# A change to a kernel

A Trainium2 kernel in raw Bass. Each change is traced through the code before it is run; then its result is given, and at the end why.

## The inputs

From the reference program:

~~~python
kernel_name = 'mk_adj_resnorm_d2_adj_r2_0dbd99'
~~~

The reference program's inputs, by name, type and shape:

~~~text
x: float32 [128, 128, 128]
adj: float32 [128, 128]
L0_gnn_Wg0: float32 [128, 128]
L0_gnn_bg0: float32 [128]
L0_gnn_Wg1: float32 [128, 128]
L0_gnn_bg1: float32 [128]
L0_gnn_Wih: float32 [4, 512, 128]
L0_gnn_Whh: float32 [4, 512, 128]
L0_gnn_bih: float32 [4, 512]
L0_gnn_bhh: float32 [4, 512]
L1_gnn_Wq: float32 [128, 128]
L1_gnn_bq: float32 [128]
L1_gnn_Wk: float32 [128, 128]
L1_gnn_bk: float32 [128]
L1_gnn_Wv: float32 [128, 128]
L1_gnn_bv: float32 [128]
L1_gnn_Wo: float32 [128, 128]
L1_gnn_bo: float32 [128]
L1_gnn_alpha: float32 []
L1_gnn_gamma: float32 []
~~~

## The kernel

This version passes the check below. Parts that the changes do not touch are left out, as marked.

~~~python
from contextlib import ExitStack
import concourse.bass as bass
from concourse import mybir
F32 = mybir.dt.float32
F32R = mybir.dt.float32r
ALU = mybir.AluOpType
ACT = mybir.ActivationFunctionType
AX = mybir.AxisListType
NB, T, D = 128, 128, 128
GB, QB = 16, 4
NG, NQ = NB // GB, GB // QB
QW = QB * T
GW = GB * T
MAX_SKIP = 4
EPS = 1e-5
MASKED = -1e30
SCALE = float(D) ** -0.5
GI, GF, GG, GO = range(4)
STEPS = ([(1, 0, 0), (4, 0, 0), (1, 1, 0), (4, 0, 1), (1, 2, 0), (4, 0, 2), (1, 3, 0), (4, 0, 3)]
         + [(2, c, s) for s in range(2) for c in range(2)]
         + [(3, c, s) for s in range(3) for c in range(2)])
NCHUNK = {1: 4, 2: 2, 3: 2, 4: 1}
NSTEP = len(STEPS)
FILL = [
# ... lines 25 to 43 left out
START = [
# ... lines 45 to 52 left out
DRAIN = [
# ... lines 54 to 72 left out
END = [
# ... lines 74 to 83 left out
LOOP_FIRST, LOOP_ROUNDS = 3, 2
def fill(it):
    return {-1: START, NG: DRAIN, NG + 1: END}.get(it, FILL)
def order(it):
    return [job for slot in fill(it) for job in slot]
EARLY, LATE = range(2)
ACT_PARTS = {"AGG1": [("hi", 0, LATE)], "PROJ1": [("hi", 1, EARLY)], "AGG2": [("hi", 0, LATE)],
# ... lines 91 to 94 left out
DVE_PARTS = {"AGG1": [("lo", 0, LATE)], "PROJ1": [("sum", 0, LATE), ("lo", 1, EARLY)],
# ... lines 96 to 99 left out
POOL_PARTS = {"AGG1": [("split", -3, LATE)], "LN1": [("norm", 0, LATE)], "KQ": [("prepare", 0, LATE)],
              "SCORE": [("norm", 1, LATE)], "OUT": [("norm", 0, LATE)]}
SP_PARTS = {"AGG1": [("load", -4, LATE)], "OUT": [("load", 1, LATE), ("store", 2, LATE)]}
def due(parts, it, k, when=LATE):
    found = []
    for later in range(3, -5, -1):
        step, wrap = (k - later) % NSTEP, -((k - later) // NSTEP)
        slots = fill(it - wrap if isinstance(it, int) else None)
        first = sum(len(slot) for slot in slots[:step])
        for n, (stage, _, _) in enumerate(slots[step]):
            found += [(first + n, wrap, part) for part, steps, at in parts.get(stage, [])
                      if steps == later and at == when]
    return found
def graph_resnorm_kernel(nc, x, adj, Wg0, bg0, Wg1, bg1, Wih, Whh, bih, bhh,
                         Wq, bq, Wk, bk, Wv, bv, Wo, bo, alpha, gamma, out):
    with ExitStack() as ctx:
        def sb(name, cols, dt=F32, rows=128):
            return ctx.enter_context(nc.sbuf_tensor(name, [rows, cols], dt))
        def sem(name):
            return ctx.enter_context(nc.semaphore(name))
        def quad(ap):
            return ap.rearrange("p (b t) -> p b t", b=QB)
        def spread(ap):
            return ap.unsqueeze(1).to_broadcast([128, QB, 128])
        gate_bank = [ctx.enter_context(nc.psum_tensor(f"gate_bank{i}", [128, 512], F32)) for i in range(4)]
        side_bank = [ctx.enter_context(nc.psum_tensor(f"side_bank{i}", [128, 512], F32)) for i in range(4)]
        ident = sb("ident", 128)
# ... lines 127 to 141 left out
        minus_half = sb("minus_half", 8)
# ... lines 143 to 145 left out
        neg_half = sb("neg_half", 4)
# ... lines 147 to 155 left out
        final = [sb(f"final{n}", GW) for n in range(2)]
# ... lines 157 to 160 left out
        x1 = sb("x1", GW)
        stats1 = sb("stats1", NQ * QB * 6)
        stats2 = sb("stats2", NQ * QB * 6)
        moments = sb("moments", 8 * 4)
        factors1 = sb("factors1", NQ * 2 * QB)
        factors2 = sb("factors2", NQ * 2 * QB)
# ... lines 167 to 178 left out
        refined = sb("refined", QW)
        refined_parts = [sb(f"refined_{h}", QW, F32R) for h in ("hi", "lo")]
        y2 = [sb(f"y2_{n}", QW) for n in range(NQ)]
        const_loaded = sem("const_loaded")
        lstm_loaded = sem("lstm_loaded")
        setup_pe = sem("setup_pe")
        weights_transposed = sem("weights_transposed")
        weights_hi = sem("weights_hi")
        weights_lo = sem("weights_lo")
        setup_dve = sem("setup_dve")
        setup_pool = sem("setup_pool")
        xg_loaded = [sem(f"xg_loaded{q}") for q in range(NQ)]
        x1_loaded = [sem(f"x1_loaded{q}") for q in range(NQ)]
        y2_stored = [sem(f"y2_stored{q}") for q in range(NQ)]
        gate_ready = [sem(f"gate_ready{i}") for i in range(4)]
# ... lines 194 to 210 left out
        y1_factors = sem("y1_factors")
        y2_factors = sem("y2_factors")
        x1_ready = sem("x1_ready")
# ... lines 214 to 222 left out
        y2_ready = sem("y2_ready")
        def f32(ap):
            return ap.bitcast(F32)
        def wait(eng, s, value):
            if not isinstance(value, int) or value > 0:
                eng.wait_ge(s, value)
        def nth(group, q):
            return group * NQ + (q + 1)
        def counted(it, f):
            if isinstance(it, int):
                return f(it)
            first = f(LOOP_FIRST)
            rate = f(LOOP_FIRST + 1) - first
            assert all(f(LOOP_FIRST + n) == first + n * rate for n in range(2 * LOOP_ROUNDS))
            return it * rate + (first - LOOP_FIRST * rate)
        def quad_stats(stats, q, b):
            at = (q * QB + b) * 6
            return stats[:, at:at + 6]
        def bat(ap, b):
            return ap[:, b * 128:(b + 1) * 128]
        def entry(job):
            it, _, place, wrap = job
            return order(it - wrap if isinstance(it, int) else None)[place]
        def group_of(job):
            it, _, _, wrap = job
            return it - (wrap + entry(job)[2])
        def parity_of(job):
            _, parity, _, wrap = job
            return (parity - wrap - entry(job)[2]) % 2
        def in_range(group):
            return not isinstance(group, int) or 0 <= group < NG
        def present(job):
            return in_range(group_of(job))
        def find(job, stage, q, groups_back=0):
            it, parity, _, wrap = job
            behind = wrap + entry(job)[2] + groups_back
            for w in range(-1, 4):
                jobs = order(it - w if isinstance(it, int) else None)
                if (stage, q, behind - w) in jobs:
                    return it, parity, jobs.index((stage, q, behind - w)), w
            return None
        def jobs_before(it, place):
            return sum(1 for t in range(-1, it + 1) for n, (_, _, lag) in enumerate(order(t))
                       if 0 <= t - lag < NG and (t < it or n < place))
        def turn(job):
            it, _, place, wrap = job
            bank = jobs_before((it if isinstance(it, int) else LOOP_FIRST) - wrap, place) % 4
            return bank, counted(it, lambda t: jobs_before(t - wrap, place) // 4)
        def products_done(eng, job):
            bank, before = turn(job)
            wait(eng, side_ready[bank], before + 1)
        def bank_read(eng, job):
            bank, before = turn(job)
            wait(eng, side_read[bank], before + 1)
        def step_group(it, k):
            return it - (STEPS[k][0] == 4)
        def has_step(it, k):
            return in_range(step_group(it, k))
        def steps_before(it, k, kind=lambda step: True):
            return counted(it, lambda t: sum(
                1 for u in range(0, t + 1) for n, step in enumerate(STEPS)
                if kind(step) and has_step(u, n) and (u < t or n < k)))
        def is_split(step):
            return step != (4, 0, 3)
        def splits_before(it, k):
            return steps_before(it, k, is_split)
        def gate_uses(it, gate, k):
            return steps_before(it, k, lambda step: gate != GF or step[2] > 0)
        def lane(p, chunk):
            return {1: 0, 4: 1}.get(p, chunk)
        def cell_of(p, chunk):
            return packed(cell[:, lane(p, chunk) * 512:(lane(p, chunk) + 1) * 512], p)
        def window(tile, p, chunk, s):
            nb = GB // NCHUNK[p]
            nw = T // p
            return tile[:, chunk * nb * T:(chunk + 1) * nb * T].rearrange(
                "h (b t) -> h b t", b=nb)[:, :, s:s + p * (nw - 1) + 1:p]
        def packed(tile, p):
            nb = GB // NCHUNK[p]
            nw = T // p
            return tile[:, 0:nb * nw].rearrange("h (b w) -> h b w", b=nb)
        def gate_tile(it, k, gate):
            turn_of = steps_before(it if isinstance(it, int) else LOOP_FIRST, k) % 2
            at = (turn_of * 4 + gate) * 512
            return gates[:, at:at + 512]
        def w_index(p, gate):
            return (p - 1) * 4 + gate
        raw_ih, raw_hh = final[1], x1
        raw = gates
        raw_at = {n: raw[:, i * 128:(i + 1) * 128] for i, n in enumerate(
            ("adj", "Wq", "Wk", "Wv", "Wo", "Wg0", "Wg1", "bg0", "bg1", "bo"))}
        transposed = raw[:, 1280:1792]
        adjT_f, wqT, wkT, wvT = (transposed[:, i * 128:(i + 1) * 128] for i in range(4))
        bq_wide = raw[:, 1792:1920]
# ... lines 317 to 324 left out
        row_sum, parent, keep, row_const = (columns[:, i:i + 1] for i in range(5, 9))
        bih_rows = raw[0:16, 2816:2944]
        bhh_rows = raw[0:16, 2944:3072]
        N_CONST = 15
        (PE_TRANSPOSED, PE_FOLDED, PE_SHIFTS, PE_MIXT, PE_OUTBIAS) = range(1, 6)
        PE_BIAS = 6
        LSTM_JOBS = [("ih", 1), ("ih", 2), ("hh", 2), ("ih", 3), ("hh", 3), ("ih", 4), ("hh", 4)]
        GATE_PARTS = [(0, 2, 0.5), (2, 3, 1.0), (3, 4, 0.5)]
        DVE_TRANSPOSED, DVE_WIDE = 1, 4
        def lstm_scale(kind, p, s):
            return s if kind == "ih" and p == 1 else 0.5 * s
        def lstm_dst(kind, p, half_index):
            w, base = (wih, (p - 1) * 4) if kind == "ih" else (whh, (p - 2) * 4)
            return w[half_index][:, base * 128:(base + 4) * 128]
        DVE_AP = 9
        DVE_MIXT = 10
        DVE_SHIFT_ROWS = 11
        DVE_BIAS_ROWS = 12
        SETUP_DVE = 35
        def weights_due(it, k):
            if isinstance(it, int) and (it, k) == (-1, 4):
                return [0]
            return [k] if isinstance(it, int) and it == 0 and 1 <= k < len(LSTM_JOBS) else []
        block = ctx.enter_context(nc.Block())
        def iterations(eng, body):
            for it in range(-1, LOOP_FIRST):
                body(it, it % 2)
            with eng.Fori(0, LOOP_ROUNDS) as pair:
                body(pair * 2 + LOOP_FIRST, LOOP_FIRST % 2)
                body(pair * 2 + (LOOP_FIRST + 1), (LOOP_FIRST + 1) % 2)
            for it in range(LOOP_FIRST + 2 * LOOP_ROUNDS, NG + 2 + 1):
                body(it, it % 2)
        x_quads = x.rearrange("(n b) t d -> n t b d", b=QB)
        out_quads = out.rearrange("(n b) t d -> n t b d", b=QB)
        @block.sync
        def _(sp):
            def load_const(dst, src):
                sp.dma_start(dst, src).then_inc(const_loaded, 16)
            with nc.allow_non_contiguous_dma(reason="bias columns, 4 bytes each"):
                load_const(raw_at["adj"], adj)
                for name, w in (("Wq", Wq), ("Wk", Wk), ("Wv", Wv), ("Wo", Wo), ("Wg0", Wg0), ("Wg1", Wg1)):
                    load_const(raw_at[name], w)
                for name, b in (("bg0", bg0), ("bg1", bg1), ("bo", bo)):
                    load_const(raw_at[name], b.rearrange("(a d) -> a d", a=1).to_broadcast([128, 128]))
                for col, b in ((bq_col, bq), (bk_col, bk), (bv_col, bv)):
                    load_const(col, b.rearrange("(d a) -> d a", a=1))
                for col, b in ((alpha_col, alpha), (gamma_col, gamma)):
                    load_const(col, b.rearrange("(a d) -> a d", a=1).to_broadcast([128, 1]))
                for q in range(NQ):
                    sp.dma_start(quad(xg[:, q * QW:(q + 1) * QW]), x_quads[q]).then_inc(xg_loaded[q], 16)
                sp.dma_start(raw_ih[:].rearrange("r (g h) -> r g h", g=16),
                             Wih.rearrange("p (g r) h -> r (p g) h", g=4)).then_inc(lstm_loaded, 16)
                sp.dma_start(raw_hh[:].rearrange("r (g h) -> r g h", g=16),
                             Whh.rearrange("p (g r) h -> r (p g) h", g=4)).then_inc(lstm_loaded, 16)
                sp.dma_start(bih_rows, bih.rearrange("p (g h) -> (p g) h", g=4)).then_inc(lstm_loaded, 16)
                sp.dma_start(bhh_rows, bhh.rearrange("p (g h) -> (p g) h", g=4)).then_inc(lstm_loaded, 16)
            def body(it, parity):
                for k in range(NSTEP):
                    if isinstance(it, int) and (it, k) == (0, 12):
                        sp.wait_ge(weights_lo, 3 * len(LSTM_JOBS))
                        for q in range(NQ):
                            sp.dma_start(quad(x1[:, q * QW:(q + 1) * QW]), x_quads[q]).then_inc(x1_loaded[q], 16)
                    for place, wrap, part in due(SP_PARTS, it, k):
                        job = (it, parity, place, wrap)
                        stage, q, _ = entry(job)
                        g = group_of(job)
                        cols = slice(q * QW, (q + 1) * QW)
                        if not present(job):
                            continue
                        if stage == "AGG1":
                            if isinstance(g, int) and g == 0:
                                continue
                            wait(sp, x_split, nth(g - 1, q))
                            sp.dma_start(quad(xg[:, cols]), x_quads[g * NQ + q]).then_inc(xg_loaded[q], 16)
                        elif part == "load":
                            if not in_range(g + 1):
                                continue
                            bank_read(sp, job)
                            sp.dma_start(quad(x1[:, cols]), x_quads[(g + 1) * NQ + q]).then_inc(x1_loaded[q], 16)
                        else:
                            wait(sp, y2_ready, nth(g, q))
                            sp.dma_start(out_quads[g * NQ + q], quad(y2[q][:])).then_inc(y2_stored[q], 16)
            iterations(sp, body)
            for q in range(NQ):
                sp.wait_ge(y2_stored[q], 16 * NG)
        @block.gpsimd
        def _(pool):
            pool.memset(minus_half[:], -0.5).then_inc(setup_pool, 1)
            pool.memset(one[:], 1.0).then_inc(setup_pool, 1)
            pool.memset(inv_d[:], 1.0 / D).then_inc(setup_pool, 1)
            pool.memset(eps[:], EPS).then_inc(setup_pool, 1)
            pool.memset(neg_half[:], -0.5).then_inc(setup_pool, 1)
            pool.memset(ident[:], 0.0).then_inc(setup_pool, 1)
            pool.wait_ge(setup_pool, 6)
            pool.affine_select(out=ident[:], in_=ident[:], compare_op=ALU.not_equal, fill=1.0,
                               base=0, pattern=[[-1, 128]], channel_multiplier=1).then_inc(setup_pool, 1)
            chain_length = 5
            norms = [0]
            def body(it, parity):
                if isinstance(it, int) and it == LOOP_FIRST + 2 * LOOP_ROUNDS:
                    norms[0] += (LOOP_ROUNDS - 1) * 2 * 2 * NQ
                def step(ins, n):
                    ins.then_inc(pool_step, 1)
                    done = norms[0] * chain_length + n
                    if not isinstance(it, int):
                        done = it * (2 * NQ * chain_length) + (done - (LOOP_FIRST + (parity != LOOP_FIRST % 2)) * 2 * NQ * chain_length)
                    pool.wait_ge(pool_step, done)
                def norm_factors(stats, q, factors, ready):
                    st = stats[:, q * QB * 6:(q + 1) * QB * 6].rearrange("p (b s) -> p b s", s=6)
                    m = moments[:].rearrange("p (k b) -> p k b", b=QB)
                    pair = moments[:, 0:8].rearrange("p (k b) -> p b k", b=QB)
                    tt = pool.tensor_tensor
                    tt(m[:, 4], st[:, :, 2], st[:, :, 5], ALU.add)
                    step(tt(pair, st[:, :, 1:5:3], minus_half[:].rearrange("p (b k) -> p b k", b=QB), ALU.mult), 1)
                    tt(m[:, 5], m[:, 4], inv_d[:], ALU.mult)
                    tt(m[:, 2], m[:, 0], m[:, 1], ALU.add)
                    step(tt(m[:, 3], m[:, 0], m[:, 1], ALU.subtract), 2)
                    tt(m[:, 4], m[:, 5], eps[:], ALU.add)
                    step(tt(m[:, 6], m[:, 3], m[:, 3], ALU.mult), 3)
                    step(tt(m[:, 7], m[:, 4], m[:, 6], ALU.add), 4)
                    step(tt(factors[:, q * 8:q * 8 + 4], m[:, 7], neg_half[:], ALU.pow), 5)
                    tt(factors[:, q * 8 + 4:q * 8 + 8], m[:, 2], factors[:, q * 8:q * 8 + 4],
                       ALU.mult).then_inc(ready, 1)
                    norms[0] += 1
                def split_x(job, q):
                    g = group_of(job)
                    n = q % 2
                    src = xg[:, q * QW:(q + 1) * QW]
                    wait(pool, xg_loaded[q], 16 * (g + 1))
                    before = find(job, "AGG1", (q - 2) % NQ, int(q < 2))
                    if before and present(before):
                        bank_read(pool, before)
                    pool.tensor_tensor(xs[n][0][:], src, one[:].to_broadcast([128, QW]), ALU.mult).then_inc(x_hi, 1)
                    wait(pool, x_hi, nth(g, q))
                    pool.tensor_tensor(xs[n][1][:], src, f32(xs[n][0][:]), ALU.subtract).then_inc(x_split, 1)
                for k in range(NSTEP):
                    for place, wrap, part in due(POOL_PARTS, it, k):
# ... lines 462 to 464 left out
                        if not present(job):
                            continue
                        if stage == "AGG1":
                            split_x(job, q)
                        elif stage == "LN1":
                            wait(pool, y1_stats, nth(g, q))
                            norm_factors(stats1, q, factors1, y1_factors)
                        elif stage == "KQ":
                            src = x1[:, q * QW:(q + 1) * QW]
                            wait(pool, x1_ready, nth(g, q))
                            wait(pool, row_ready, nth(g, q) - 1)
                            pool.tensor_tensor(quad(row_product[:]), quad(src), spread(query_row[:]),
                                               ALU.mult).then_inc(row_product_ready, 1)
                            wait(pool, y2_stored[q], 16 * g)
                            pool.tensor_tensor(quad(y2[q][:]), quad(src), spread(out_bias[:]),
                                               ALU.add).then_inc(y2_base, 1)
                        elif stage == "SCORE":
                            wait(pool, exp_inverse, nth(g, q))
                            pool.tensor_tensor(quad(prob[:]), quad(expo[:]),
                                               exp_inv[:].unsqueeze(2).to_broadcast([128, QB, 128]),
                                               ALU.mult).then_inc(prob_ready, 1)
                        else:
                            wait(pool, y2_stats, nth(g, q))
                            norm_factors(stats2, q, factors2, y2_factors)
            iterations(pool, body)
        @block.scalar
        def _(act):
            def copy(dst, src, **kw):
                return act.activation(dst, src, ACT.Copy, **kw)
            def split_weights(j):
                kind, p = LSTM_JOBS[j]
                act.wait_ge(weights_transposed, j + 1)
                for a, b, s in GATE_PARTS:
                    copy(lstm_dst(kind, p, 0)[:, a * 128:b * 128], gate_bank[GF][:, a * 128:b * 128],
                         scale=lstm_scale(kind, p, s)).then_inc(weights_hi, 1)
            def side_part(job, part):
                stage, q, _ = entry(job)
                bank = side_bank[turn(job)[0]][:]
                g = group_of(job)
                h2 = [tile[:, q * QW:(q + 1) * QW] for tile in state[parity_of(job)]]
                done = act_hi.get(stage)
                if stage in ("AGG1", "AGG2", "XT", "VAL", "PT"):
                    dst = {"AGG1": agg1, "AGG2": agg2, "XT": x1T[q % 2], "VAL": value[q % 2], "PT": probT}[stage]
                    products_done(act, job)
                    copy(dst[0][:], bank).then_inc(done, 1)
                elif stage in ("LN1", "OUT"):
                    tile, factors, known, ready = (
                        (x1[:, q * QW:(q + 1) * QW], factors1, y1_factors, x1_ready) if stage == "LN1"
                        else (y2[q], factors2, y2_factors, y2_ready))
                    wait(act, known, nth(g, q))
                    for b in range(QB):
                        at = q * 8 + b
                        ins = act.activation(bat(tile, b), bat(tile, b), ACT.Identity,
                                             scale=factors[:, at:at + 1], bias=factors[:, at + 4:at + 5])
                    ins.then_inc(ready, 1)
                elif stage == "KQ" and part == "shift":
                    wait(act, row_product_ready, nth(g, q))
                    for b in range(QB):
                        ins = copy(bat(row_product, b), bat(row_product, b),
                                   accum_out=row_shift[:, q * QB + b:q * QB + b + 1])
                    ins.then_inc(row_ready, 1)
                elif stage == "KQ":
                    products_done(act, job)
                    act.activation(query[0][:], bank, ACT.Identity, bias=key_bias[:, 0:1]).then_inc(done, 1)
                elif stage in ("PROJ1", "PROJ2"):
                    bank_read(act, job)
                    src, dst = (sum1[:], h1[0][:]) if stage == "PROJ1" else (sum2[:], h2[0])
                    act.activation(dst, src, ACT.Relu).then_inc(done, 1)
                elif part == "exp":
                    wait(act, score_max, nth(g, q))
                    for b in range(QB):
                        ins = act.activation(bat(expo, b), bat(score, b), ACT.Exp, bias=neg_max[:, b:b + 1],
                                             accum_out=exp_sum[:, b:b + 1])
                    ins.then_inc(exp_ready, 1)
                else:
                    bank_read(act, job)
                    copy(refined_parts[0][:], refined[:]).then_inc(done, 1)
            def side_parts(it, parity, k, when):
                for place, wrap, part in due(ACT_PARTS, it, k, when):
                    if present((it, parity, place, wrap)):
                        side_part((it, parity, place, wrap), part)
            def body(it, parity):
                for k, (p, c, s) in enumerate(STEPS):
                    if has_step(it, k):
                        for gate in (GI, GG, GF, GO):
                            if gate == GF and s == 0:
                                continue
                            wait(act, gate_ready[gate], gate_uses(it, gate, k) + 1)
                            act.activation(packed(gate_tile(it, k, gate), p), packed(gate_bank[gate], p), ACT.Tanh,
                                           bias=gate_bias[:, w_index(p, gate):w_index(p, gate) + 1]
                                           ).then_inc(gate_read[gate], 1)
                    side_parts(it, parity, k, EARLY)
                    if has_step(it, k):
                        wait(act, cell_ready, steps_before(it, k) + 1)
                        act.activation(packed(cell_tanh, p), cell_of(p, c), ACT.Tanh, scale=0.5
                                       ).then_inc(cell_tanh_ready, 1)
                    side_parts(it, parity, k, LATE)
                    for j in weights_due(it, k):
                        split_weights(j)
            iterations(act, body)
        @block.vector
        def _(dve):
            count = [0]
            def done(ins):
                count[0] += 1
                ins.then_inc(setup_dve, 1)
            def own():
                dve.wait_ge(setup_dve, count[0])
            ts, tt, stt, cp = dve.tensor_scalar, dve.tensor_tensor, dve.scalar_tensor_tensor, dve.tensor_copy
            dve.wait_ge(const_loaded, 16 * N_CONST)
            dve.wait_ge(setup_pe, PE_TRANSPOSED)
            done(cp(transposed, side_bank[0][:]))
            done(cp(bq_wide, bq_col.to_broadcast([128, 128])))
# ... lines 578 to 625 left out
            done(ts(mask_bias[:], mask_bias[:], row_const, None, ALU.add))
            dve.wait_ge(setup_pe, PE_OUTBIAS)
            done(cp(out_bias[:], gate_bank[0][:, 0:128]))
            dve.wait_ge(setup_pe, PE_BIAS)
            done(ts(gate_bias[:], gate_bank[1][:, 0:16], 0.5, None, ALU.mult))
            own()
            done(cp(gate_bias[:, 2:16:4], gate_bank[1][:, 2:16:4]))
            assert count[0] == SETUP_DVE, count[0]
            def split_weights(j):
                kind, p = LSTM_JOBS[j]
                dve.wait_ge(weights_hi, 3 * (j + 1))
                for a, b, s in GATE_PARTS:
                    cols = slice(a * 128, b * 128)
                    stt(out=lstm_dst(kind, p, 1)[:, cols], in0=gate_bank[GF][:, cols],
                        scalar=lstm_scale(kind, p, s), in1=f32(lstm_dst(kind, p, 0)[:, cols]),
                        op0=ALU.mult, op1=ALU.subtract).then_inc(weights_lo, 1)
            def side_part(job, part):
                stage, q, _ = entry(job)
                number, _ = turn(job)
                bank = side_bank[number][:]
                read = side_read[number]
                g = group_of(job)
                h2 = [tile[:, q * QW:(q + 1) * QW] for tile in state[parity_of(job)]]
                if stage in ("AGG1", "AGG2", "XT", "VAL", "PT"):
                    dst = {"AGG1": agg1, "AGG2": agg2, "XT": x1T[q % 2], "VAL": value[q % 2], "PT": probT}[stage]
                    wait(dve, act_hi[stage], nth(g, q))
                    tt(dst[1][:], bank, f32(dst[0][:]), ALU.subtract).then_inc(read, 1)
                elif stage == "KQ":
                    wait(dve, act_hi[stage], nth(g, q))
                    stt(out=query[1][:], in0=bank, scalar=key_bias[:, 0:1], in1=f32(query[0][:]),
                        op0=ALU.add, op1=ALU.subtract).then_inc(read, 1)
                elif stage in ("PROJ1", "PROJ2"):
                    total, const = (sum1, bias1) if stage == "PROJ1" else (sum2, bias2)
                    if part == "sum":
                        if isinstance(g, int) and g == 0:
                            wait(dve, h1_split if stage == "PROJ1" else h2_split, nth(g, q) - 1)
                        products_done(dve, job)
                        tt(quad(total[:]), quad(bank), spread(const[:]), ALU.add).then_inc(read, 1)
# ... lines 664 to 720 left out
            def new_hidden(it, k, parity):
                p, c, s = STEPS[k]
                to = packed(gate_tile(it, k, GO), p)
                parity = (parity - (p == 4)) % 2
                kept = s == p - 1
                full = window(final[parity], p, c, s) if kept else packed(fresh, p)
                count = steps_before(it, k) + 1
                wait(dve, gate_read[GO], gate_uses(it, GO, k) + 1)
                wait(dve, cell_tanh_ready, count)
                stt(out=full, in0=to, scalar=1.0, in1=packed(cell_tanh, p), op0=ALU.add, op1=ALU.mult
                    ).then_inc(h_full, 1)
                if not is_split((p, c, s)):
                    return
                hi, lo = ((window(t, p, c, s) for t in state[parity]) if kept
                          else (packed(t, p) for t in hidden[lane(p, c)]))
                wait(dve, h_full, count)
                cp(hi, full).then_inc(h_hi, 1)
                wait(dve, h_hi, splits_before(it, k) + 1)
                tt(lo, full, f32(hi), ALU.subtract).then_inc(h_split, 1)
            def side_parts(it, parity, k, when):
                for place, wrap, part in due(DVE_PARTS, it, k, when):
                    if present((it, parity, place, wrap)):
                        side_part((it, parity, place, wrap), part)
            def body(it, parity):
                for k in range(NSTEP):
                    if has_step(it, k):
                        new_cell(it, k)
                    side_parts(it, parity, k, EARLY)
                    if has_step(it, k):
                        new_hidden(it, k, parity)
                    side_parts(it, parity, k, LATE)
                    for j in weights_due(it, k):
                        split_weights(j)
            iterations(dve, body)
        @block.tensor
        def _(pe):
            def mm(dst, lhsT, rhs, start, stop):
                return nc.tensor.matmul(dst, lhsT, rhs, start=start, stop=stop)
            pe.wait_ge(const_loaded, 16 * N_CONST)
            pe.wait_ge(setup_pool, 7)
            for i, name in enumerate(("adj", "Wq", "Wk", "Wv")):
                ins = nc.tensor.transpose(bat(side_bank[0], i), raw_at[name], ident[:])
            ins.then_inc(setup_pe, 1)
            pe.wait_ge(setup_dve, DVE_WIDE)
            mm(side_bank[3][:, 128:256], bk_wide, wqT, True, True)
            mm(side_bank[1][:, 0:128], adjT_f, raw_at["bg0"], True, True)
            mm(side_bank[1][:, 128:256], raw_at["bg1"], adjT_f, True, True)
            mm(side_bank[1][:, 256:384], wqT, wkT, True, True)
            mm(side_bank[1][:, 384:512], wvT, raw_at["Wo"], True, True).then_inc(setup_pe, 1)
            mm(side_bank[2][:, 0:128], bv_wide, raw_at["Wo"], True, True)
            mm(side_bank[2][:, 128:129], wkT, bq_col, True, True)
            mm(side_bank[2][:, 130:131], bq_wide, bk_col, True, True).then_inc(setup_pe, 1)
            pe.wait_ge(setup_dve, DVE_AP)
            nc.tensor.transpose(side_bank[3][:, 0:128], mixing, ident[:]).then_inc(setup_pe, 1)
            pe.wait_ge(setup_dve, DVE_SHIFT_ROWS)
            mm(gate_bank[0][:, 0:128], mixT_f, shift_rows, True, True).then_inc(setup_pe, 1)
            pe.wait_ge(setup_dve, DVE_BIAS_ROWS)
            nc.tensor.transpose(gate_bank[1][:, 0:16], bih_rows, ident[0:16, 0:16]).then_inc(setup_pe, 1)
            pe.wait_ge(setup_dve, SETUP_DVE)
            def transpose_weights(j):
                kind, p = LSTM_JOBS[j]
                if j > 0:
                    pe.wait_ge(weights_lo, 3 * j)
                src = raw_ih if kind == "ih" else raw_hh
                for gate in range(4):
                    ins = nc.tensor.transpose(bat(gate_bank[GF], gate), bat(src, w_index(p, gate)), ident[:])
                ins.then_inc(weights_transposed, 1)
            def three(dst, a, b, start, stop):
                mm(dst, a[0], b[0], start, False)
                mm(dst, a[0], b[1], False, False)
                return mm(dst, a[1], b[0], False, stop)
            def both(pair, cut):
                return [cut(t) for t in pair]
            def side_job(job):
                stage, q, _ = entry(job)
                number, before = turn(job)
                bank = side_bank[number]
                g = group_of(job)
                wait(pe, side_read[number], before)
                def per_batch(a, b_of):
                    for i in range(QB):
                        ins = three(bat(bank, i), both(a, lambda t: bat(t, i)), b_of(i), True, True)
                    return ins
                if stage == "AGG1":
                    wait(pe, x_split, nth(g, q))
                    ins = per_batch(xs[q % 2], lambda i: both(adjT, lambda t: t[:]))
                elif stage == "PROJ1":
                    bank_read(pe, find(job, "AGG1", q))
                    ins = per_batch(agg1, lambda i: both(wg0, lambda t: t[:]))
                elif stage == "AGG2":
                    wait(pe, h1_split, nth(g, q))
                    ins = per_batch(h1, lambda i: both(adjT, lambda t: t[:]))
                elif stage == "PROJ2":
                    bank_read(pe, find(job, "AGG2", q))
                    ins = three(bank[:], both(wg1, lambda t: t[:]), both(agg2, lambda t: t[:]), True, True)
                elif stage == "LN1":
                    wait(pe, h_full, steps_before(g + 1, STEPS.index((4, 0, 3))) + 1)
                    for i in range(QB):
                        ins = nc.tensor.transpose(bat(bank, i), bat(final[parity_of(job)], q * QB + i), ident[:])
                elif stage == "XT":
                    wait(pe, x1_ready, nth(g, q))
                    for i in range(QB):
                        ins = nc.tensor.transpose(bat(bank, i), bat(x1, q * QB + i), ident[:])
                elif stage == "KQ":
                    bank_read(pe, find(job, "XT", q))
                    ins = three(bank[:], both(kq, lambda t: t[:]), both(x1T[q % 2], lambda t: t[:]), True, True)
                elif stage == "VAL":
                    ins = per_batch(x1T[q % 2], lambda i: both(vo, lambda t: t[:]))
                elif stage == "SCORE":
                    bank_read(pe, find(job, "KQ", q))
                    ins = per_batch(query, lambda i: both(x1T[q % 2], lambda t: bat(t, i)))
                elif stage == "PT":
                    wait(pe, prob_ready, nth(g, q))
                    for i in range(QB):
                        ins = nc.tensor.transpose(bat(bank, i), bat(prob, i), ident[:])
                elif stage == "PV":
                    needed = {turn(ref)[0]: ref for ref in sorted(
                        (find(job, "PT", q), find(job, "VAL", q)), key=lambda ref: (-ref[3], ref[2]))}
                    for at, ref in needed.items():
                        if at != number:
                            bank_read(pe, ref)
                    ins = per_batch(probT, lambda i: both(value[q % 2], lambda t: bat(t, i)))
                else:
                    wait(pe, refined_split, nth(g, q))
                    ins = three(bank[:], both(mixT, lambda t: t[:]), both(refined_parts, lambda t: t[:]), True, True)
                ins.then_inc(side_ready[number], 1)
            def lstm_step(it, k, parity):
                p, c, s = STEPS[k]
                used = [g for g in (GI, GG, GF, GO) if g != GF or s > 0]
                own_state = state[(parity - (p == 4)) % 2]
                if isinstance(it, int) and step_group(it, k) == 0:
                    kind = "ih" if s == 0 else "hh"
                    pe.wait_ge(weights_lo, 3 * (LSTM_JOBS.index((kind, p)) + 1))
                if p == 1:
                    wait(pe, h2_split, nth(it, c))
                elif p == 4:
                    wait(pe, h_split, splits_before(it, 0))
                else:
                    end = (1, 2 * c + 1, 0) if p == 2 else (2, c, 1)
                    wait(pe, h_split, splits_before(it, STEPS.index(end)) + 1)
                inputs = both(own_state, lambda t: window(t, p, c, s))
                for gate in used:
                    at = w_index(p, gate)
                    wait(pe, gate_read[gate], gate_uses(it, gate, k))
                    ins = three(packed(gate_bank[gate], p), both(wih, lambda t: bat(t, at)), inputs, True, s == 0)
                    if s == 0:
                        ins.then_inc(gate_ready[gate], 1)
                if s > 0:
                    wait(pe, h_split, splits_before(it, STEPS.index((p, c, s - 1))) + 1)
                    for gate in used:
                        at = (p - 2) * 4 + gate
                        three(packed(gate_bank[gate], p), both(whh, lambda t: bat(t, at)),
                              both(hidden[lane(p, c)], lambda t: packed(t, p)), False, True).then_inc(gate_ready[gate], 1)
            def body(it, parity):
                for k in range(NSTEP):
                    if has_step(it, k):
                        lstm_step(it, k, parity)
                    slots = fill(it if isinstance(it, int) else None)
                    first = sum(len(slot) for slot in slots[:k])
                    for place in range(first, first + len(slots[k])):
                        if present((it, parity, place, 0)):
                            side_job((it, parity, place, 0))
                    for j in weights_due(it, k):
                        transpose_weights(j)
            iterations(pe, body)
_INS = ['x', 'adj', 'L0_gnn_Wg0', 'L0_gnn_bg0', 'L0_gnn_Wg1', 'L0_gnn_bg1', 'L0_gnn_Wih', 'L0_gnn_Whh',
        'L0_gnn_bih', 'L0_gnn_bhh', 'L1_gnn_Wq', 'L1_gnn_bq', 'L1_gnn_Wk', 'L1_gnn_bk', 'L1_gnn_Wv',
        'L1_gnn_bv', 'L1_gnn_Wo', 'L1_gnn_bo', 'L1_gnn_alpha', 'L1_gnn_gamma']
def kernel(**inputs):
    import numpy as _np
# ... lines 891 to 895 left out
    for name in _INS:
        a = _np.ascontiguousarray(inputs[name]).reshape(_np.shape(inputs[name]) or (1,))
        arrays[f"in_{name}_dram"] = a
        args.append(nc.dram_tensor(f"in_{name}_dram", a.shape, _mybir.dt.from_np(a.dtype), kind="ExternalInput").ap())
    args.append(nc.dram_tensor("out_0_dram", (NB, T, D), F32, kind="ExternalOutput").ap())
# ... lines 901 to 904 left out
~~~

## The check

Each version is built for the chip and then run in the instruction-level simulator with its race detector on. The run must end, and the outputs must be finite and agree with the reference within bounds. A version can fail by a data race, a semaphore race, a deadlock, NaN or inf, wrong values, a read of memory that it has not written, or a refusal by the build. The simulator fills memory that was never written with NaN and refuses most reads of bytes that still belong to an earlier tile.

## Change 1, to the kernel above

~~~diff
--- before.py
+++ after.py
@@ -182,9 +182,7 @@
         const_loaded = sem("const_loaded")
         lstm_loaded = sem("lstm_loaded")
         setup_pe = sem("setup_pe")
-        weights_transposed = sem("weights_transposed")
-        weights_hi = sem("weights_hi")
-        weights_lo = sem("weights_lo")
+        setup_act = sem("setup_act")
         setup_dve = sem("setup_dve")
         setup_pool = sem("setup_pool")
         xg_loaded = [sem(f"xg_loaded{q}") for q in range(NQ)]
@@ -253,6 +251,13 @@
             return not isinstance(group, int) or 0 <= group < NG
         def present(job):
             return in_range(group_of(job))
+        def scalar_applies(job):
+            it, _, _, wrap = job
+            return isinstance(it, int) and it - wrap >= NG
+        def scalar_norms_before(job):
+            it, _, place, wrap = job
+            return sum(1 for t in range(NG, it - wrap + 1) for n, (stage, _, _) in enumerate(order(t))
+                       if stage == entry(job)[0] and (t < it - wrap or n < place))
         def find(job, stage, q, groups_back=0):
             it, parity, _, wrap = job
             behind = wrap + entry(job)[2] + groups_back
@@ -307,7 +312,7 @@
             return gates[:, at:at + 512]
         def w_index(p, gate):
             return (p - 1) * 4 + gate
-        raw_ih, raw_hh = final[1], x1
+        raw_ih, raw_hh = final
         raw = gates
         raw_at = {n: raw[:, i * 128:(i + 1) * 128] for i, n in enumerate(
             ("adj", "Wq", "Wk", "Wv", "Wo", "Wg0", "Wg1", "bg0", "bg1", "bo"))}
@@ -328,7 +333,8 @@
         N_CONST = 15
         (PE_TRANSPOSED, PE_FOLDED, PE_SHIFTS, PE_MIXT, PE_OUTBIAS) = range(1, 6)
         PE_BIAS = 6
-        LSTM_JOBS = [("ih", 1), ("ih", 2), ("hh", 2), ("ih", 3), ("hh", 3), ("ih", 4), ("hh", 4)]
+        PE_LSTM = 7
+        LSTM_JOBS = [("ih", 1), ("ih", 2), ("ih", 3), ("ih", 4), ("hh", 2), ("hh", 3), ("hh", 4)]
         GATE_PARTS = [(0, 2, 0.5), (2, 3, 1.0), (3, 4, 0.5)]
         DVE_TRANSPOSED, DVE_WIDE = 1, 4
         def lstm_scale(kind, p, s):
@@ -340,11 +346,7 @@
         DVE_MIXT = 10
         DVE_SHIFT_ROWS = 11
         DVE_BIAS_ROWS = 12
-        SETUP_DVE = 35
-        def weights_due(it, k):
-            if isinstance(it, int) and (it, k) == (-1, 4):
-                return [0]
-            return [k] if isinstance(it, int) and it == 0 and 1 <= k < len(LSTM_JOBS) else []
+        SETUP_DVE = 35 + 3 * len(LSTM_JOBS)
         block = ctx.enter_context(nc.Block())
         def iterations(eng, body):
             for it in range(-1, LOOP_FIRST):
@@ -378,12 +380,10 @@
                              Whh.rearrange("p (g r) h -> r (p g) h", g=4)).then_inc(lstm_loaded, 16)
                 sp.dma_start(bih_rows, bih.rearrange("p (g h) -> (p g) h", g=4)).then_inc(lstm_loaded, 16)
                 sp.dma_start(bhh_rows, bhh.rearrange("p (g h) -> (p g) h", g=4)).then_inc(lstm_loaded, 16)
+                for q in range(NQ):
+                    sp.dma_start(quad(x1[:, q * QW:(q + 1) * QW]), x_quads[q]).then_inc(x1_loaded[q], 16)
             def body(it, parity):
                 for k in range(NSTEP):
-                    if isinstance(it, int) and (it, k) == (0, 12):
-                        sp.wait_ge(weights_lo, 3 * len(LSTM_JOBS))
-                        for q in range(NQ):
-                            sp.dma_start(quad(x1[:, q * QW:(q + 1) * QW]), x_quads[q]).then_inc(x1_loaded[q], 16)
                     for place, wrap, part in due(SP_PARTS, it, k):
                         job = (it, parity, place, wrap)
                         stage, q, _ = entry(job)
@@ -418,34 +418,42 @@
             pool.wait_ge(setup_pool, 6)
             pool.affine_select(out=ident[:], in_=ident[:], compare_op=ALU.not_equal, fill=1.0,
                                base=0, pattern=[[-1, 128]], channel_multiplier=1).then_inc(setup_pool, 1)
-            chain_length = 5
-            norms = [0]
+            chain = [0]
+            chain_per_iteration = 2 * NQ * 6
             def body(it, parity):
                 if isinstance(it, int) and it == LOOP_FIRST + 2 * LOOP_ROUNDS:
-                    norms[0] += (LOOP_ROUNDS - 1) * 2 * 2 * NQ
-                def step(ins, n):
+                    chain[0] += (LOOP_ROUNDS - 1) * 2 * chain_per_iteration
+                def step(ins):
                     ins.then_inc(pool_step, 1)
-                    done = norms[0] * chain_length + n
+                    chain[0] += 1
+                    done = chain[0]
                     if not isinstance(it, int):
-                        done = it * (2 * NQ * chain_length) + (done - (LOOP_FIRST + (parity != LOOP_FIRST % 2)) * 2 * NQ * chain_length)
+                        first = LOOP_FIRST + (parity != LOOP_FIRST % 2)
+                        done = it * chain_per_iteration + (done - first * chain_per_iteration)
                     pool.wait_ge(pool_step, done)
-                def norm_factors(stats, q, factors, ready):
+                def normalise(job, stats, factors, known, tile, ready):
+                    q = entry(job)[1]
+                    factors = factors[:, q * 8:q * 8 + 8]
                     st = stats[:, q * QB * 6:(q + 1) * QB * 6].rearrange("p (b s) -> p b s", s=6)
                     m = moments[:].rearrange("p (k b) -> p k b", b=QB)
                     pair = moments[:, 0:8].rearrange("p (k b) -> p b k", b=QB)
                     tt = pool.tensor_tensor
                     tt(m[:, 4], st[:, :, 2], st[:, :, 5], ALU.add)
-                    step(tt(pair, st[:, :, 1:5:3], minus_half[:].rearrange("p (b k) -> p b k", b=QB), ALU.mult), 1)
+                    step(tt(pair, st[:, :, 1:5:3], minus_half[:].rearrange("p (b k) -> p b k", b=QB), ALU.mult))
                     tt(m[:, 5], m[:, 4], inv_d[:], ALU.mult)
                     tt(m[:, 2], m[:, 0], m[:, 1], ALU.add)
-                    step(tt(m[:, 3], m[:, 0], m[:, 1], ALU.subtract), 2)
+                    step(tt(m[:, 3], m[:, 0], m[:, 1], ALU.subtract))
                     tt(m[:, 4], m[:, 5], eps[:], ALU.add)
-                    step(tt(m[:, 6], m[:, 3], m[:, 3], ALU.mult), 3)
-                    step(tt(m[:, 7], m[:, 4], m[:, 6], ALU.add), 4)
-                    step(tt(factors[:, q * 8:q * 8 + 4], m[:, 7], neg_half[:], ALU.pow), 5)
-                    tt(factors[:, q * 8 + 4:q * 8 + 8], m[:, 2], factors[:, q * 8:q * 8 + 4],
-                       ALU.mult).then_inc(ready, 1)
-                    norms[0] += 1
+                    step(tt(m[:, 6], m[:, 3], m[:, 3], ALU.mult))
+                    step(tt(m[:, 7], m[:, 4], m[:, 6], ALU.add))
+                    rstd = factors[:, 0:4]
+                    step(tt(rstd, m[:, 7], neg_half[:], ALU.pow))
+                    if scalar_applies(job):
+                        tt(factors[:, 4:8], m[:, 2], rstd, ALU.mult).then_inc(known, 1)
+                    else:
+                        step(tt(quad(tile), quad(tile), m[:, 2].unsqueeze(2).to_broadcast([128, QB, 128]), ALU.add))
+                        tt(quad(tile), quad(tile), rstd.unsqueeze(2).to_broadcast([128, QB, 128]),
+                           ALU.mult).then_inc(ready, 1)
                 def split_x(job, q):
                     g = group_of(job)
                     n = q % 2
@@ -468,7 +476,7 @@
                             split_x(job, q)
                         elif stage == "LN1":
                             wait(pool, y1_stats, nth(g, q))
-                            norm_factors(stats1, q, factors1, y1_factors)
+                            normalise(job, stats1, factors1, y1_factors, x1[:, q * QW:(q + 1) * QW], x1_ready)
                         elif stage == "KQ":
                             src = x1[:, q * QW:(q + 1) * QW]
                             wait(pool, x1_ready, nth(g, q))
@@ -485,18 +493,17 @@
                                                ALU.mult).then_inc(prob_ready, 1)
                         else:
                             wait(pool, y2_stats, nth(g, q))
-                            norm_factors(stats2, q, factors2, y2_factors)
+                            normalise(job, stats2, factors2, y2_factors, y2[q][:], y2_ready)
             iterations(pool, body)
         @block.scalar
         def _(act):
             def copy(dst, src, **kw):
                 return act.activation(dst, src, ACT.Copy, **kw)
-            def split_weights(j):
-                kind, p = LSTM_JOBS[j]
-                act.wait_ge(weights_transposed, j + 1)
+            for j, (kind, p) in enumerate(LSTM_JOBS):
+                act.wait_ge(setup_pe, PE_LSTM + j)
                 for a, b, s in GATE_PARTS:
-                    copy(lstm_dst(kind, p, 0)[:, a * 128:b * 128], gate_bank[GF][:, a * 128:b * 128],
-                         scale=lstm_scale(kind, p, s)).then_inc(weights_hi, 1)
+                    copy(lstm_dst(kind, p, 0)[:, a * 128:b * 128], side_bank[j % 4][:, a * 128:b * 128],
+                         scale=lstm_scale(kind, p, s)).then_inc(setup_act, 1)
             def side_part(job, part):
                 stage, q, _ = entry(job)
                 bank = side_bank[turn(job)[0]][:]
@@ -508,10 +515,12 @@
                     products_done(act, job)
                     copy(dst[0][:], bank).then_inc(done, 1)
                 elif stage in ("LN1", "OUT"):
+                    if not scalar_applies(job):
+                        return
                     tile, factors, known, ready = (
                         (x1[:, q * QW:(q + 1) * QW], factors1, y1_factors, x1_ready) if stage == "LN1"
                         else (y2[q], factors2, y2_factors, y2_ready))
-                    wait(act, known, nth(g, q))
+                    wait(act, known, scalar_norms_before(job) + 1)
                     for b in range(QB):
                         at = q * 8 + b
                         ins = act.activation(bat(tile, b), bat(tile, b), ACT.Identity,
@@ -559,8 +568,6 @@
                         act.activation(packed(cell_tanh, p), cell_of(p, c), ACT.Tanh, scale=0.5
                                        ).then_inc(cell_tanh_ready, 1)
                     side_parts(it, parity, k, LATE)
-                    for j in weights_due(it, k):
-                        split_weights(j)
             iterations(act, body)
         @block.vector
         def _(dve):
@@ -630,15 +637,16 @@
             done(ts(gate_bias[:], gate_bank[1][:, 0:16], 0.5, None, ALU.mult))
             own()
             done(cp(gate_bias[:, 2:16:4], gate_bank[1][:, 2:16:4]))
+            for j, (kind, p) in enumerate(LSTM_JOBS):
+                for n, (a, b, s) in enumerate(GATE_PARTS):
+                    dve.wait_ge(setup_act, 3 * j + n + 1)
+                    if n == 0:
+                        dve.wait_ge(setup_act, 3 * (j + 1))
+                    cols = slice(a * 128, b * 128)
+                    done(stt(out=lstm_dst(kind, p, 1)[:, cols], in0=side_bank[j % 4][:, cols],
+                             scalar=lstm_scale(kind, p, s), in1=f32(lstm_dst(kind, p, 0)[:, cols]),
+                             op0=ALU.mult, op1=ALU.subtract))
             assert count[0] == SETUP_DVE, count[0]
-            def split_weights(j):
-                kind, p = LSTM_JOBS[j]
-                dve.wait_ge(weights_hi, 3 * (j + 1))
-                for a, b, s in GATE_PARTS:
-                    cols = slice(a * 128, b * 128)
-                    stt(out=lstm_dst(kind, p, 1)[:, cols], in0=gate_bank[GF][:, cols],
-                        scalar=lstm_scale(kind, p, s), in1=f32(lstm_dst(kind, p, 0)[:, cols]),
-                        op0=ALU.mult, op1=ALU.subtract).then_inc(weights_lo, 1)
             def side_part(job, part):
                 stage, q, _ = entry(job)
                 number, _ = turn(job)
@@ -749,8 +757,6 @@
                     if has_step(it, k):
                         new_hidden(it, k, parity)
                     side_parts(it, parity, k, LATE)
-                    for j in weights_due(it, k):
-                        split_weights(j)
             iterations(dve, body)
         @block.tensor
         def _(pe):
@@ -776,15 +782,15 @@
             mm(gate_bank[0][:, 0:128], mixT_f, shift_rows, True, True).then_inc(setup_pe, 1)
             pe.wait_ge(setup_dve, DVE_BIAS_ROWS)
             nc.tensor.transpose(gate_bank[1][:, 0:16], bih_rows, ident[0:16, 0:16]).then_inc(setup_pe, 1)
-            pe.wait_ge(setup_dve, SETUP_DVE)
-            def transpose_weights(j):
-                kind, p = LSTM_JOBS[j]
-                if j > 0:
-                    pe.wait_ge(weights_lo, 3 * j)
+            pe.wait_ge(setup_dve, SETUP_DVE - 3 * len(LSTM_JOBS))
+            for j, (kind, p) in enumerate(LSTM_JOBS):
+                if j >= 4:
+                    pe.wait_ge(setup_dve, SETUP_DVE - 3 * (len(LSTM_JOBS) - j + 3))
                 src = raw_ih if kind == "ih" else raw_hh
                 for gate in range(4):
-                    ins = nc.tensor.transpose(bat(gate_bank[GF], gate), bat(src, w_index(p, gate)), ident[:])
-                ins.then_inc(weights_transposed, 1)
+                    ins = nc.tensor.transpose(bat(side_bank[j % 4], gate), bat(src, w_index(p, gate)), ident[:])
+                ins.then_inc(setup_pe, 1)
+            pe.wait_ge(setup_dve, SETUP_DVE)
             def three(dst, a, b, start, stop):
                 mm(dst, a[0], b[0], start, False)
                 mm(dst, a[0], b[1], False, False)
@@ -848,9 +854,6 @@
                 p, c, s = STEPS[k]
                 used = [g for g in (GI, GG, GF, GO) if g != GF or s > 0]
                 own_state = state[(parity - (p == 4)) % 2]
-                if isinstance(it, int) and step_group(it, k) == 0:
-                    kind = "ih" if s == 0 else "hh"
-                    pe.wait_ge(weights_lo, 3 * (LSTM_JOBS.index((kind, p)) + 1))
                 if p == 1:
                     wait(pe, h2_split, nth(it, c))
                 elif p == 4:
@@ -880,8 +883,6 @@
                     for place in range(first, first + len(slots[k])):
                         if present((it, parity, place, 0)):
                             side_job((it, parity, place, 0))
-                    for j in weights_due(it, k):
-                        transpose_weights(j)
             iterations(pe, body)
 _INS = ['x', 'adj', 'L0_gnn_Wg0', 'L0_gnn_bg0', 'L0_gnn_Wg1', 'L0_gnn_bg1', 'L0_gnn_Wih', 'L0_gnn_Whh',
         'L0_gnn_bih', 'L0_gnn_bhh', 'L1_gnn_Wq', 'L1_gnn_bq', 'L1_gnn_Wk', 'L1_gnn_bk', 'L1_gnn_Wv',
~~~

### Trace

1. The hunks in order.
 - Semaphores: `weights_transposed`, `weights_hi` and `weights_lo` go, and `setup_act` comes.
 - New helpers: `scalar_applies` and `scalar_norms_before`.
 - `raw_ih, raw_hh` become `final[0]` and `final[1]`, so x1 is no longer a staging tile.
 - `LSTM_JOBS` is reordered, `PE_LSTM = 7` is added, `SETUP_DVE = 35 + 21 = 56`, and `weights_due` goes.
 - SP: the first x1 load moves into setup.
 - Pool: `normalise` replaces `norm_factors`. It has 6 counted steps and writes x1 or y2 itself unless `scalar_applies`.
 - ACT: weight hi parts come from `side_bank[j % 4]` in setup, and LN1/OUT return early for most jobs.
 - DVE: weight lo parts move into setup, counted in `setup_dve`.
 - PE: the transposes move into setup, into side banks. The per-step weight waits go.

2. Staging buffers. `final` has two tiles of GW = 2048 columns, and 16 blocks of 128 fit exactly. PE must read them after the two loads on `lstm_loaded`. The printed lines hold no wait on that semaphore. The left-out DVE setup produces `DVE_BIAS_ROWS` from the bias rows, and PE waits for 35 of `setup_dve` before the first transpose, as it did in the first version. Those DVE lines are left out, so the load order is inherited and unaltered. The later overwrite of `final` by `new_hidden` is on DVE, after its waits for `setup_act` up to 21. ACT gives 19 to 21 only after `setup_pe` reaches 13, PE's last transpose. The overwrite is ordered.

3. PE counts. Setup increments give 1 (transposes), 2, 3, 4 (mixing), 5 (out bias), 6 (bias rows), then 7 to 13 for j = 0 to 6. ACT waits `PE_LSTM + j`, which is 7 to 13. They agree.

4. Reuse of side banks. Did setup still need them? PE waits for `SETUP_DVE - 21 = 35`, the count DVE had at its old end, so its setup reads are complete. For j = 4 the wait is 56 - 3*6 = 38 = 35 + 3: job 0 is finished on DVE. For j = 5 it is 41, for j = 6 it is 44. Job 4 writes bank 0, job 5 bank 1, job 6 bank 2, each after the matching lo parts.

5. PSUM collision between ACT and DVE. For n = 0 DVE waits `3 * j + 1` and then `3 * (j + 1)`, so all three ACT copies of job j are complete before DVE reads that bank. ACT then moves to job j+1 in another bank. ACT reaches bank 0 again at j = 4 only after PE, which waited for DVE's 38. The Trainium skill's PSUM page calls even read against read on one bank and quadrant a collision; none is possible here.

6. Is there a cycle in setup? PE job 4 needs DVE job 0, DVE job 0 needs ACT job 0, ACT needs PE job 0. PE issues jobs 0 to 3 with no such wait. DVE reaches its weight loop after PE_BIAS = 6, which PE gives before waiting for 35. The chain runs out.

7. Main loop after setup. PE waits for 56 before any side job, so `wih`, `whh` and the side banks are complete. This covers the removed waits on `weights_lo` per LSTM step, though not the SP one at (0, 12). The SP one guarded x1 as `raw_hh`, a role x1 no longer has. `x1_loaded[q]` still gets one 16 for group 0, and the next load follows OUT of group 0. `raw = gates` is overwritten by ACT only after `gate_ready`, from PE after 56.

8. Pool arithmetic. m0 and m1 are half means negated, and m2 = m0 + m1 = -mean. m7 is the variance plus eps, and rstd is m7 to the power -0.5. The old form was x*rstd + (-mean*rstd). The new one is (x - mean)*rstd, the same function. `m[:, 2].unsqueeze(2)` gives [128, 4, 1] broadcast to [128, 4, 128], matching `quad(tile)`. All operands are fp32 in SBUF, legal on Pool.

9. Pool hazards. The add reads m2, written before step 2's wait. rstd was waited for. The multiply reads the tile after the add's step. The next norm overwrites m2 after the add has completed. The DVE producer of the tile is covered by `y1_stats` or `y2_stats`, the root of the old ACT ordering too; the DVE lines are left out.

10. Step counts in the loop. Four q for each of two norms, times 6, is 48 per iteration. For the first loop body `done = it * 48 + (chain - 3 * 48)`: at it = 3 it is chain, at 5 it is chain + 96. The second body uses first = 4. On leaving at it = 7, two of four iterations were traced, and `(2 - 1) * 2 * 48 = 96` is added. Later norms with 5 steps count one by one, in integer iterations. No mismatch.

11. Who applies the norm? NG = 8, and the loop covers 3 to 6, so entries with `it - wrap >= 8` are always integers. Both engines use the entry's iteration, so a part of an iteration-7 job carried into 8 is Pool's on both sides. ACT's wait is the count of same-stage entries from iteration 8 plus one. It matches `known` only if no LN1 or OUT entry of DRAIN/END is absent, since `order(t)` is not filtered. Those tables are left out. They are separate tail lists, and nothing printed shows an absent entry.

12. Could `x1_ready` or `y2_ready` be a semaphore race with two incrementers? Pool increments for all entries below 8, then ACT. The norm parts on Pool stand at step offset 0, so Pool takes them in entry order. ACT's first increment waits for `known`, posted by a later Pool instruction after several `pool_step` waits. Every Pool increment therefore precedes every ACT one, and `nth(g, q)` has one meaning throughout. SP's store and Pool's KQ wait see the same order.

13. Lost ordering. ACT used to wait for Pool at each LN1 and OUT. Could `expo` be rewritten while Pool forms `prob`? ACT's exp waits `score_max`, which follows PE's SCORE. PE's PT waits `prob_ready`, and PE is in order, so PT(q) before SCORE(q+1) would close it. The slot tables and DVE's softmax lines are left out, so this remains open, without printed evidence of a failure. `factors1` has no ACT reader before the tail. `stats2` reuse is still closed by `y2_ready`, the store, `y2_stored` and `y2_base`.

14. Deadlock in the main loop. Pool waits for the same statistics as before and needs ACT less. Its KQ wait on `x1_ready` meets its own earlier increment, or ACT's in the tail, as before. No new cycle.

15. Weighing. No fault follows from the printed lines. The riskiest new access is the shared increment of `x1_ready` and `y2_ready` across Pool and ACT, closed by `wait(act, known, scalar_norms_before(job) + 1)` behind Pool's in-order chain. The residual risks are an absent tail entry (a hang) and the lost ACT-after-Pool order (a race). The forecast is a pass.

Verdict before the run: it passes the check (chance of passing: 77 in 100).

### Result

The version passed the check.

## Why change 1 passed

A near version deadlocked:

~~~text
DeadlockException: Deadlock detected!
simulate(): machine quiescent with 28 timeline(s) still parked — deadlock:
  core 0 I-11558: parked on SemWait { wait: SyncWait { sync_type: semaphore, id: 131, ant_name: Some("side_read1"), wait_mode: sem_ge_imm, wait_value: Some(84), wait_reg: None }, receive_overhead_ns: 29 }
  core 0 I-1573: parked on SemWait { wait: SyncWait { sync_type: semaphore, id: 164, ant_name: Some("exp_inverse"), wait_mode: sem_ge_imm, wait_value: Some(26), wait_reg: None }, receive_overhead_ns: 35 }
[cut]
~~~

From that version to this one:

~~~diff
--- before.py
+++ after.py
@@ -255,4 +255,8 @@
             it, _, _, wrap = job
             return isinstance(it, int) and it - wrap >= NG
+        def scalar_norms_before(job):
+            it, _, place, wrap = job
+            return sum(1 for t in range(NG, it - wrap + 1) for n, (stage, _, _) in enumerate(order(t))
+                       if stage == entry(job)[0] and (t < it - wrap or n < place))
         def find(job, stage, q, groups_back=0):
             it, parity, _, wrap = job
@@ -517,5 +521,5 @@
                         (x1[:, q * QW:(q + 1) * QW], factors1, y1_factors, x1_ready) if stage == "LN1"
                         else (y2[q], factors2, y2_factors, y2_ready))
-                    wait(act, known, nth(g, q))
+                    wait(act, known, scalar_norms_before(job) + 1)
                     for b in range(QB):
                         at = q * 8 + b
~~~

The easiest place to break was the count on `y1_factors` and `y2_factors`. In `normalise`, Pool now runs `then_inc(known, 1)` only under `if scalar_applies(job)`, so from entry iteration 8 on. For earlier entries it writes the tile itself and increments `ready`. The semaphore therefore stands at 0 when the first tail norm arrives, and ACT must count from there. `wait(act, known, scalar_norms_before(job) + 1)` does that per stage: 1, 2, and so on.

The near version kept `wait(act, known, nth(g, q))`, where `nth` is `group * NQ + (q + 1)`. A late group asks for a value counted over all groups, for instance 29 for group 7, q 0, which the few tail increments cannot reach. ACT then likely parks at its first tail norm.

The message shows a wait on `exp_inverse` for 26, which is `nth(6, 1)` in Pool's SCORE part, and one on `side_read1` for 84, likely PE's. Both are likely downstream of ACT. The ACT wait itself is not in the printed part. The rule comes from the code: a `wait_ge` value must count the increments that are really issued.

The trace in hindsight. The forecast was right. Step 11 decided it: it compares ACT's wait with the increments of `known` from iteration 8 on. Step 12 adds that `x1_ready` and `y2_ready` keep one total although Pool and then ACT increment them. The recount agrees: `SETUP_DVE` 56, PE waits 38, 41 and 44, 48 chain steps per iteration, 96 added after the loop. Step 2 rested on left-out DVE setup lines, step 11 on the left-out tail tables, step 13 on left-out slot tables and softmax lines. The pass settles in the simulator the absent tail entry of step 11 and the lost ordering of step 13. It settles nothing about the chip.

To carry over. When an increment becomes conditional, recount every wait on that semaphore from the increments still issued; a value counted over all groups deadlocks once only the last ones increment.
